# A change to a kernel

A Trainium2 kernel in Tile. Each change is traced through the code before it is run; then its result is given, and at the end why.

## The inputs

From the reference program:

~~~python
kernel_name = 'mk_gnn_preln_d2_gnn_r8_7d0ddf'
~~~

The reference program's inputs, by name, type and shape:

~~~text
x: float32 [1250, 1024]
src: int32 [41250]
dst: int32 [41250]
edge_type_2: int32 [41250]
L0_gnn_ln_weight: float32 [1024]
L0_gnn_W_rel: float32 [2, 1024, 286]
L0_gnn_W_root: float32 [1024, 286]
L0_gnn_conv_bias: float32 [286]
L0_gnn_wo_weight: float32 [286, 1024]
L1_gnn_W: float32 [1024, 1024]
L1_gnn_a: float32 [1, 2048]
~~~

## The kernel

This version passes the check below. Parts that the changes do not touch are left out, as marked.

~~~python
from contextlib import ExitStack
import concourse.bass as bass
import concourse.tile as tile
from concourse import mybir
from concourse.masks import make_identity
from concourse._compat import with_exitstack
F32 = mybir.dt.float32
F16 = mybir.dt.float16
BF16 = mybir.dt.bfloat16
I32 = mybir.dt.int32
U16 = mybir.dt.uint16
AF = mybir.ActivationFunctionType
ALU = mybir.AluOpType
AX = mybir.AxisListType
PSUM = bass.MemoryType.PSUM
def _bcast_rows(ap, n_part, width, offset=0):
    return bass.AP(tensor=ap.tensor, offset=ap.offset + offset, ap=[[0, n_part], [1, width]])
F32R = mybir.dt.float32r
N = 1250
T = 10
ROWS = [min(128, N - t * 128) for t in range(T)]
PE_ = 125
J = 3
GE = J * PE_
NG = 110
W = 16
NPAD = 1280
def general_arm(tc, out_ctx, x, src, dst, etype, ln_w, w_rel, w_root, conv_bias, wo, w_gat, a_gat, out,
                ident, ones, eps5, eps6, const, wt, xs_full, cnt_raw):
    nc = tc.nc
    ctx = out_ctx
    N, D = x.shape
    E = src.shape[0]
    F = w_root.shape[1]
    P = 125
    T = N // P
    NCH = E // P
    QP = 110
    J = NCH // QP
    U = 8
    KD = D // 128
# ... lines 42 to 45 left out
    xs = [t_[:P] for t_ in xs_full]
    cnt = cnt_raw.bitcast(U16)[:P, :T * 2 * N].rearrange("p (t r n) -> p t r n", t=T, r=2)
    lnw = const.tile([128, KD], F32, name="lnw_g")
    bias = const.tile([P, F], F32, name="bias_g")
    wpool_ctx = ExitStack()
    wo_p = wpool_ctx.enter_context(tc.tile_pool(name="wo_p", bufs=1, side="right"))
    wcat = [w[:, :3 * F] for w in wt]
    wo_sb = wo_p.tile([128, 3, D], F32, name="wo_g")
    with ExitStack() as ec:
        ep = ec.enter_context(tc.tile_pool(name="ep", bufs=1))
        eraw = ep.tile([QP, 3, J * P], I32, name="eraw")
        for i, (a, eng) in enumerate(((dst, nc.sync), (src, nc.scalar), (etype, nc.gpsimd))):
            eng.dma_start(eraw[:, i, :], a.rearrange("(q e) -> q e", q=QP))
        lnw_row = ep.tile([KD, 128], F32, name="lnw_row")
# ... lines 60 to 68 left out
        dstf = ep.tile([QP, J, P], F32, name="dstf")
# ... lines 70 to 76 left out
        meta = ep.tile([P, NCH + U, 2], F32, name="meta")
        nc.vector.memset(meta[:, NCH:, :], -4.0 * N)
        nodes = ep.tile([P, N], F16, name="nodes")
        nc.gpsimd.iota(nodes, pattern=[[1, N]], base=0, channel_multiplier=0,
                       allow_small_or_imprecise_dtypes=True)
        keys = ep.tile([P, T, 2, 128], F16, name="keys")
        nc.gpsimd.iota(keys, pattern=[[P, T], [N, 2], [1, 128]], base=-N, channel_multiplier=0,
                       allow_small_or_imprecise_dtypes=True)
        first_node = ep.tile([QP, T, J], F32, name="first_node")
        nc.gpsimd.iota(first_node, pattern=[[P, T], [0, J]], base=0, channel_multiplier=0,
                       allow_small_or_imprecise_dtypes=True)
        chunk_no = ep.tile([QP, J], F32, name="chunk_no")
        nc.gpsimd.iota(chunk_no, pattern=[[1, J]], base=1, channel_multiplier=J,
                       allow_small_or_imprecise_dtypes=True)
# ... lines 91 to 108 left out
        with tc.tile_pool(name="eps", bufs=2, space=PSUM) as eps:
            for i in range(2):
                for j in range(J):
                    pt = eps.tile([128, 128], F32, name="pt")
# ... lines 113 to 116 left out
            pt = eps.tile([128, 128], F32, name="pt")
# ... lines 118 to 120 left out
            pt = eps.tile([128, 128], F32, name="pt")
# ... lines 122 to 127 left out
            pt = eps.tile([128, 128], F32, name="pt")
# ... lines 129 to 140 left out
        for t in range(T):
# ... lines 142 to 144 left out
            end = nc.values_load(bounds[:, 1, t:t + 1], min_val=0, max_val=NCH)
# ... lines 146 to 161 left out
    yh = ctx.enter_context(tc.tile_pool(name="yh", bufs=1))
    ps = ctx.enter_context(tc.tile_pool(name="ps", bufs=2, space=PSUM))
    sm = ctx.enter_context(tc.tile_pool(name="sm", bufs=4))
    def small(name):
        return sm.tile([P, 1], F32, name=name)
    def norm_relu(work, xt):
# ... lines 168 to 172 left out
        rstd = small("rstd")
        nc.scalar.activation(rstd, mv[:, 1:2], AF.Sqrt, bias=eps5[:P], scale=1.0)
        nc.vector.reciprocal(rstd, rstd)
        nmr = small("nmr")
        nc.vector.scalar_tensor_tensor(nmr, mv[:, 0:1], -1.0, rstd, op0=ALU.mult, op1=ALU.mult)
        h = work.tile([P, D], F32, name="h")
        nc.scalar.activation(h, xt, AF.Relu, bias=nmr, scale=rstd)
# ... lines 180 to 183 left out
            pt = ps.tile([128, 4, 128], F32, name="tp", bufs=4)
# ... lines 185 to 201 left out
    with tc.tile_pool(name="work1", bufs=1) as work:
        def norms(t, _):
            h = norm_relu(work, xs[t])
            sq = work.tile([P, D], F32, name="sq", bufs=1)
            ssq = small("ssq")
            nc.scalar.activation(sq, h, AF.Square, accum_out=ssq)
            rms = small("rms")
            nc.scalar.activation(rms, ssq, AF.Sqrt, bias=eps6[:P], scale=1.0 / D)
            nc.vector.reciprocal(rms, rms)
            nc.gpsimd.tensor_add(xs[t], xs[t], h)
            return h, rms
        def turn(t, kept):
            h, rms = kept
            return transposed(work, h, lnw), rms
        def products(t, kept):
            hT, rms = kept
            py = ps.tile([P, 2, 512], F32, name="mm")
            for n in range(2):
                for k in range(KD):
                    nc.tensor.matmul(py[:, n, :HALF], hT[:, k, :], wcat[k][:, n * HALF:(n + 1) * HALF],
                                     start=(k == 0), stop=(k == KD - 1))
            y = yh.tile([P, WY], F32, name=f"y{t}", tag=f"yh{t}")
            ys[t] = y
            nc.vector.scalar_tensor_tensor(y[:, :F], py[:, 0, :F], rms, bias, op0=ALU.mult, op1=ALU.add)
            nc.vector.tensor_scalar(y[:, F:HALF], py[:, 0, F:HALF], rms, None, op0=ALU.mult)
            nc.scalar.activation(y[:, HALF:2 * F], py[:, 1, :2 * F - HALF], AF.Copy, scale=rms)
            nc.scalar.activation(y[:, 2 * F + 1:3 * F + 1], py[:, 1, 2 * F - HALF:HALF], AF.Copy, scale=rms)
# ... lines 229 to 231 left out
    wg = wt
    for k in range(KD):
        nc.sync.dma_start(wg[k], w_gat[k * 128:(k + 1) * 128, :])
    with tc.tile_pool(name="work2", bufs=1) as work:
        def by_src(t, _):
            both = []
            for r in range(2):
                cf = work.tile([P, N], F32, name="cf", bufs=1)
                nc.gpsimd.tensor_copy(cf, cnt[:, t, r, :])
                cs = work.tile([P, T, P], F32, name=f"cs{r}")
                for g0 in range(0, T, 4):
                    n = min(4, T - g0)
                    pt = ps.tile([128, 4, 128], F32, name="tp", bufs=4)
                    for i in range(n):
                        s = g0 + i
                        nc.tensor.transpose(pt[:P, i, :P], cf[:, s * P:(s + 1) * P], ident[:P, :P])
                    nc.scalar.activation(cs[:, g0:g0 + n, :], pt[:P, :n, :P], AF.Copy)
                both.append(cs)
            return both
        def means(t, both):
            pm = ps.tile([P, 2, 512], F32, name="mm")
            for r, cs in enumerate(both):
# ... lines 254 to 258 left out
            for r in range(2):
                inv = small("inv")
                nc.vector.tensor_scalar_max(inv, pm[:, r, F:F + 1], 1.0)
                nc.vector.reciprocal(inv, inv)
                nc.vector.scalar_tensor_tensor(o, pm[:, r, :F], inv, ys[t][:, :F] if r == 0 else o,
                                               op0=ALU.mult, op1=ALU.add)
# ... lines 265 to 268 left out
            nc.vector.scalar_tensor_tensor(o, o, 0.0, ex, op0=ALU.max, op1=ALU.add)
            return o
        def way_back(t, o):
            pt = ps.tile([128, 4, 128], F32, name="tp", bufs=4)
            for i, (f0, f1) in enumerate(FB):
                nc.tensor.transpose(pt[:f1 - f0, i, :P], o[:, f0:f1], ident[:P, :P])
# ... lines 275 to 277 left out
            po = ps.tile([P, 2, 512], F32, name="mm")
            for n in range(2):
                for i, (f0, f1) in enumerate(FB):
                    nc.tensor.matmul(po[:, n, :], oT[:f1 - f0, i, :],
                                     wo_sb[:f1 - f0, i, n * 512:(n + 1) * 512],
                                     start=(i == 0), stop=(i == 2))
            nc.vector.tensor_add(xs[t], xs[t], po.rearrange("p a b -> p (a b)"))
        in_stages(by_src, means, way_back)
    hs = {}
    n_al = const.tile([P, T], F32, name="n_al")
    n_ar = const.tile([P, T], F32, name="n_ar")
    with tc.tile_pool(name="work3", bufs=1) as work:
        a_sb = work.tile([P, 2, D], F32, name="a_sb", bufs=1)
        nc.scalar.dma_start(a_sb.rearrange("p a d -> p (a d)"), _bcast_rows(a_gat, P, 2 * D))
        def product(t, hT):
            ph = ps.tile([P, 2, 512], F32, name="mm")
            for n in range(2):
                for k in range(KD):
                    nc.tensor.matmul(ph[:, n, :], hT[:, k, :], wg[k][:, n * 512:(n + 1) * 512],
                                     start=(k == 0), stop=(k == KD - 1))
            hg = yh.tile([P, D], F32, name=f"h{t}", tag=f"yh{t}")
            hs[t] = hg
            nc.scalar.activation(hg, ph.rearrange("p a b -> p (a b)"), AF.Copy)
            for i, acc in enumerate((n_al, n_ar)):
                scr = work.tile([P, D], F32, name="scr", bufs=1)
                nc.vector.scalar_tensor_tensor(scr, hg, -1.0, a_sb[:, i, :], op0=ALU.mult, op1=ALU.mult,
                                               accum_out=acc[:, t:t + 1])
        in_stages(lambda t, _: norm_relu(work, xs[t]), lambda t, h: transposed(work, h, None), product)
    wpool_ctx.close()
    with tc.tile_pool(name="work4", bufs=1) as work:
        rows = work.tile([P, T, P], F32, name="rows", bufs=1)
        for g0 in range(0, T, 4):
            n = min(4, T - g0)
            pt = ps.tile([128, 4, 128], F32, name="tp", bufs=4)
            for i in range(n):
                nc.tensor.transpose(pt[:P, i, :P], n_al[:, g0 + i:g0 + i + 1].to_broadcast([P, P]),
                                    ident[:P, :P])
            nc.vector.tensor_copy(rows[:, g0:g0 + n, :], pt[:P, :n, :P])
        def weights(s, _):
            cols = slice(s * P, (s + 1) * P)
            c = work.tile([P, T, P], F32, name="c")
            nc.vector.tensor_tensor(c, cnt[:, :, 0, cols], cnt[:, :, 1, cols], ALU.add)
            z = work.tile([P, T, P], F32, name="z")
            nc.vector.tensor_tensor(z, rows[:, s:s + 1, :].to_broadcast([P, T, P]),
                                    n_ar[:, :, None].to_broadcast([P, T, P]), ALU.add)
            nc.vector.scalar_tensor_tensor(z, z, 0.1, z, op0=ALU.mult, op1=ALU.min)
            nc.vector.scalar_tensor_tensor(z, c, 1e30, z, op0=ALU.mult, op1=ALU.min)
# ... lines 325 to 327 left out
        def sums(s, c):
            pp = ps.tile([P, 2, 512], F32, name="mm")
            prs = ps.tile([128, 4, 128], F32, name="tp", bufs=4)
            for t in range(T):
                st, sp = t == 0, t == T - 1
                nc.tensor.matmul(prs[:P, 0, 0:1], c[:, t, :], ones[:P], start=st, stop=sp)
                for n in range(2):
                    nc.tensor.matmul(pp[:, n, :], c[:, t, :], hs[t][:, n * 512:(n + 1) * 512],
                                     start=st, stop=sp)
            inv = small("inv")
            nc.vector.tensor_scalar_add(inv, prs[:P, 0, 0:1], 1e-5)
            nc.vector.reciprocal(inv, inv)
            hp = work.tile([P, D], F32, name="hp")
            nc.vector.tensor_scalar(hp, pp.rearrange("p a b -> p (a b)"), inv, None, op0=ALU.mult)
            ex = work.tile([P, D], F32, name="ex")
            nc.vector.tensor_scalar_min(ex, hp, 0.0)
            nc.scalar.activation(ex, ex, AF.Exp)
            nc.vector.scalar_tensor_tensor(ex, ex, -1.0, xs[s], op0=ALU.add, op1=ALU.add)
# ... lines 346 to 354 stand in the diff
    KD = D // 128
    HF = F // 2
    FB = [(0, 128), (128, 256)]
    cnt = cnt_raw.rearrange("p (h r n) -> p h r n", h=T, r=2)
    cnt_w = cnt_raw.rearrange("p (c n) -> p c n", n=NPAD)
    yh = ctx.enter_context(tc.tile_pool(name="yh", bufs=1))
    ps = ctx.enter_context(tc.tile_pool(name="ps", bufs=2, space=PSUM))
    sm = ctx.enter_context(tc.tile_pool(name="sm", bufs=4))
    def small(name):
        return sm.tile([128, 1], F32, name=name)
    def bank(name, dtype=F32):
        return ps.tile([128, 4, 128], dtype, name=name, tag="tp", bufs=3)
    def own_bank(name):
        return ps.tile([128, 4, 128], F32, name=name, tag="own", bufs=1)
    def norm_relu(work, xt, n):
        st = sm.tile([128, 2, 6], F32, name="st")
# ... lines 371 to 374 left out
        rstd = small("rstd")
        nc.scalar.activation(rstd[:n], mv[:n, 1:2], AF.Sqrt, bias=eps5[:n], scale=1.0)
        nc.vector.reciprocal(rstd[:n], rstd[:n])
        nmr = small("nmr")
        nc.vector.scalar_tensor_tensor(nmr[:n], mv[:n, 0:1], -1.0, rstd[:n], op0=ALU.mult, op1=ALU.mult)
        h = work.tile([128, D], F32, name="h")
        nc.scalar.activation(h[:n], xt[:n], AF.Relu, bias=nmr[:n], scale=rstd[:n])
        return h
    def transposed(work, h, n, turn):
        hT = work.tile([128, KD, 128], F32, name="hT", bufs=2)
        for g in range(KD // 4):
            pt = bank("tp")
            for i in range(4):
                k = 4 * g + i
                nc.tensor.transpose(pt[:, i, :n], h[:n, k * 128:(k + 1) * 128], ident[:n, :n])
            o = hT[:, 4 * g:4 * g + 4, :n]
            if (g + turn) % 2 == 0:
                nc.scalar.activation(o, pt[:, :, :n], AF.Copy)
            else:
                nc.vector.tensor_copy(o, pt[:, :, :n])
        return hT
# ... lines 396 to 401 stand in the diff
        los = {}
        def low_hots(q):
            los[q // 2] = hot.tile([PE_, 128, 2 * J], BF16, name="lo", bufs=2)
            nc.vector.tensor_tensor(
                los[q // 2], iota_lo,
                lows[:, q:q + 2, :].rearrange("p q j -> p (q j)")[:, None, :].to_broadcast([PE_, 128, 2 * J]),
                ALU.is_equal,
            )
        def carry_hots(q, q1):
            nc.vector.tensor_tensor(hot_ck[:, q:q1], iota_ck[:, None, :].to_broadcast([PE_, q1 - q, 2 * T]),
                                    ck[:, q:q1, None].to_broadcast([PE_, q1 - q, 2 * T]), ALU.is_equal)
        def chunks():
            for q in range(NG):
                if q % 2 == 0 and q // 2 not in los:
                    low_hots(q)
                if q in (10, 40, 75):
                    carry_hots(q, {10: 40, 40: 75, 75: NG}[q])
                acc = (own_bank if q % 4 == 3 else bank)("acc").rearrange("p a b -> p (a b)")
                a3 = acc[:, :2 * T * W].rearrange("p (c w) -> p c w", w=W)
                if q:
                    last = los[(q - 1) // 2][:, :, ((q - 1) % 2) * J + J - 1]
                    carry = (a3[:, :, 0:1], last, hot_ck[:, q - 1, :, None])
                for j in range(J):
                    key = hot.tile([PE_, 2 * T * W], BF16, name="key")
                    nc.vector.tensor_scalar(key, iota_key, keys[:, q, j:j + 1], None, op0=ALU.is_equal)
                    nc.tensor.matmul(acc[:, :2 * T * W], los[q // 2][:, :, (q % 2) * J + j], key, start=(j == 0),
                                     stop=(j == J - 1))
# ... lines 429 to 435 stand in the diff
        chunk = chunks()
        def some(n):
            for _ in range(n):
                next(chunk, None)
        hs_, hTs, rmss, sts, mvs, rstds, pys, rests_ = {}, {}, {}, {}, {}, {}, {}, {}
        def statistics(t, i):
            n = ROWS[t]
            if i == 0:
                sts[t] = sm.tile([128, 2, 6], F32, name="st")
            nc.vector.bn_stats(sts[t][:n, i, :], xs[t][:n, i * 512:(i + 1) * 512])
            if i == 1:
                mvs[t] = mv = sm.tile([128, 2], F32, name="mv")
                nc.vector.bn_aggr(mv[:n], sts.pop(t)[:n])
                rstds[t] = rstd = small("rstd")
                nc.scalar.activation(rstd[:n], mv[:n, 1:2], AF.Sqrt, bias=eps5[:n], scale=1.0)
        def norm(t):
            n, mv, rstd = ROWS[t], mvs.pop(t), rstds.pop(t)
            nc.vector.reciprocal(rstd[:n], rstd[:n])
# ... lines 454 to 460 stand in the diff
            ssq = small("ssq")
            nc.scalar.activation(sq[:n], hs_[t][:n], AF.Square, accum_out=ssq[:n])
            rmss[t] = rms = small("rms")
            nc.scalar.activation(rms[:n], ssq[:n], AF.Sqrt, bias=eps6[:n], scale=1.0 / D)
        def turn(t, g):
            if g == 0:
                hTs[t] = work.tile([128, KD, 128], F32, name="hT", bufs=2), []
            n, pt = ROWS[t], bank("tp")
            hTs[t][1].append(pt)
            for i in range(4):
                k = 4 * g + i
                nc.tensor.transpose(pt[:, i, :n], hs_[t][:n, k * 128:(k + 1) * 128], ident[:n, :n])
        def scaled(t, g):
# ... lines 474 to 480 stand in the diff
        def residual(t):
            n = ROWS[t]
            nc.gpsimd.dma_start(xs[t][:n], hs_.pop(t)[:n], accum_op=ALU.add)
        def first_part(t):
            n, py = ROWS[t], pys[t]
            nc.vector.reciprocal(rmss[t][:n], rmss[t][:n])
            rms = rmss[t]
            y = yh.tile([128, F + 3 * (F + 2)], F32, name=f"y{t}", tag=f"yh{t}")
            y0, yb = y[:, :F], y[:, F:].bitcast(BF16).rearrange("p (s r f) -> p s r f", s=3, r=2)
            y0s[t], ybs[t] = y0, yb
            nc.vector.scalar_tensor_tensor(
                y0[:n].rearrange("p (a b) -> p a b", a=2), py[:n, :, F:F + HF], rms[:n],
                bias[:n].rearrange("p (a b) -> p a b", a=2), op0=ALU.mult, op1=ALU.add,
            )
            nc.scalar.activation(yb[:n, 0, :, :F], py[:n, :, :F], AF.Copy, scale=rms[:n])
            nc.gpsimd.memset(yb[:n, 0, :, F:F + 1], 1.0)
        def second_part(t):
            n, py, yb, rms = ROWS[t], pys.pop(t), ybs[t], rmss.pop(t)
            rest = work.tile([128, D], F32, name="rest", tag="rest", bufs=1)[:, :2 * F].rearrange("p (r f) -> p r f", r=2)
            rests_[t] = rest
            nc.vector.scalar_tensor_tensor(rest[:n], py[:n, :, :F], rms[:n], yb[:n, 0, :, :F],
                                           op0=ALU.mult, op1=ALU.subtract)
            nc.scalar.activation(yb[:n, 1, :, :F], rest[:n], AF.Copy)
# ... lines 504 to 526 stand in the diff
                    elif i == 7:
                        second_part(t - 1)
                    elif i == 10:
# ... lines 530 to 541 stand in the diff
                    elif i == 11:
                        norm(t + 2)
                    elif i == 13:
                        square(t + 2)
                if t + 1 < T:
                    if i in (8, 10):
                        turn(t + 1, i // 10)
                    elif i == 9:
                        scaled(t + 1, 0)
                    elif i == 12:
# ... lines 552 to 558 stand in the diff
            part(T - 1)
    wg = wt
    H = D // 2
    w2 = [w.rearrange("p (h c) -> p h c", h=2) for w in wg]
    for k in range(KD):
        nc.sync.dma_start(w2[k][:, :, :H], w_gat[k * 128:(k + 1) * 128, :].rearrange("p (h c) -> p h c", h=2))
    work = ctx.enter_context(tc.tile_pool(name="work2", bufs=1))
    def long_tile(name):
        return work.tile([128, T * 128], F32, name=name, tag="z", bufs=2)
    def turned(name):
        return work.tile([128, KD, 128], F32, name=name, tag="hT", bufs=2)
    wo_of = [long_tile("wo")[:, :D], long_tile("wo")[:, :D]]
    for (f0, f1), w in zip(FB, wo_of):
        nc.scalar.dma_start(w, wo[f0:f1, :])
    FR = F - 256
    rest_w = work.tile([128, D], F32, name="rest_w", tag="h")
    nc.gpsimd.memset(rest_w, 0.0)
    for i in range(4):
        nc.scalar.dma_start(rest_w[32 * i:32 * i + FR], wo[256:F, :])
    high_w = turned("high_w").rearrange("p k n -> p (k n)")
    nc.vector.tensor_scalar(high_w.bitcast(I32), rest_w.bitcast(I32), -4096, None, op0=ALU.bitwise_and)
    wo4 = work.tile([128, D], F32R, name="wo4")
    nc.vector.tensor_copy(wo4, high_w)
    for i in (1, 3):
        p = slice(32 * i, 32 * i + 32)
        nc.vector.tensor_tensor(wo4[p], rest_w[p], high_w[p], ALU.subtract)
    rests = [meta[:, D + 128 * i:D + 128 * i + 128].rearrange("p (a b) -> p a b", a=4) for i in range(2)]
    nc.gpsimd.memset(meta[:, D:D + 256], 0.0)
    os2 = [meta[:, 288 * i:288 * i + F] for i in range(2)]
    a_of = [turned("a").rearrange("p k n -> p (k n)") for _ in range(2)]
    for i in range(2):
        nc.scalar.dma_start(a_of[i], _bcast_rows(a_gat, 128, D, offset=i * D))
    def score_columns(k):
        for i in range(2):
            scr = work.tile([128, D], F32, name="scr", tag="h")
            nc.vector.scalar_tensor_tensor(scr.rearrange("p (h c) -> p h c", h=2), w2[k][:, :, :H], -1.0,
                                           a_of[i].rearrange("p (h c) -> p h c", h=2), op0=ALU.mult,
                                           op1=ALU.mult, accum_out=w2[k][:, i, H:])
    def means(t):
        n = ROWS[t]
        pm = ps.tile([128, 2, 512], F32, name="mm")
        for r in range(2):
            for h in range(T):
                k = ROWS[h]
                for s in range(3):
                    f = F + 1 if s == 0 else F
                    nc.tensor.matmul(pm[:n, r, :f], cnt[:k, h, r, t * 128:t * 128 + n],
# ... lines 606 to 608 left out
        for r in range(2):
            inv = small("inv")
            nc.vector.tensor_scalar_max(inv[:n], pm[:n, r, F:F + 1], 1.0)
            nc.vector.reciprocal(inv[:n], inv[:n])
            nc.vector.scalar_tensor_tensor(o[:n], pm[:n, r, :F], inv[:n], y0s[t][:n] if r == 0 else o[:n],
                                           op0=ALU.mult, op1=ALU.add)
        ex = bias
# ... lines 616 to 618 left out
        nc.vector.scalar_tensor_tensor(o[:n], o[:n], 0.0, ex[:n], op0=ALU.max, op1=ALU.add)
        return o
    copied = {}
    def turn_back(t, o):
        n = ROWS[t]
        pt = bank("tp")
        r = rests[t % 2]
        last = o[:n, None, 256:F].to_broadcast([n, 2, FR])
        nc.vector.tensor_scalar(r[:n, :2, :FR].bitcast(I32), last.bitcast(I32), -4096, None,
                                op0=ALU.bitwise_and)
        nc.vector.tensor_tensor(r[:n, 2:, :FR], last, r[:n, :2, :FR], ALU.subtract)
        for i, a in enumerate((o[:n, :128], o[:n, 128:256], r[:n].rearrange("p a b -> p (a b)"))):
            nc.tensor.transpose(pt[:, i, :n], a, ident[:n, :n])
        oT = meta[:, 576:832].rearrange("p (a b) -> p a b", a=2)
# ... lines 633 to 636 left out
    def way_back(t, turned_o):
        n = ROWS[t]
        oT, rT = turned_o
        po = ps.tile([128, 2, 512], F32, name="mm")
        for c in range(2):
            cs = slice(c * 512, (c + 1) * 512)
            for i in range(2):
                nc.tensor.matmul(po[:n, c, :], oT[:, i, :n], wo_of[i][:, cs], start=(i == 0), stop=False)
            nc.tensor.matmul(po[:n, c, :], rT[:, :n], wo4[:, cs], start=False, stop=True)
        nc.vector.tensor_add(xs[t][:n], xs[t][:n], po[:n].rearrange("p a b -> p (a b)"))
    CUTS = [(0, 342), (342, 684), (684, D + 2)]
    hs = {}
    score = const.tile([128, 2, T], F32, name="score")
    nc.vector.memset(score, 0.0)
    n_al, n_ar = score[:, 0, :], score[:, 1, :]
    rows = meta[:, D + 2:D + 2 + T * 128].rearrange("p (t n) -> p t n", t=T)
    def three(name):
        pp = ps.tile([128, 2, 512], F32, name="mm")
        return pp, bank(name).rearrange("p a b -> p (a b)")
    def new_h(t):
        hg = yh.tile([128, D + 2], F32, name=f"h{t}", tag=f"yh{t}")
        hs[t] = hg
        return hg.rearrange("p (h c) -> p h c", h=2)
    def scores(t):
        n = ROWS[t]
# ... lines 662 to 664 left out
    def product(t, hT):
        n = ROWS[t]
        pp, p3 = three("p3")
        for i, (c0, c1) in enumerate(CUTS):
            o = pp[:n, i, :c1 - c0] if i < 2 else p3[:n, :c1 - c0]
            for k in range(KD):
                nc.tensor.matmul(o, hT[:, k, :n], wg[k][:, c0:c1], start=(k == 0), stop=(k == KD - 1))
        new_h(t)
        hg = hs[t]
        nc.scalar.activation(hg[:n, :684].rearrange("p (a b) -> p a b", a=2), pp[:n, :, :342], AF.Copy)
        nc.vector.tensor_copy(hg[:n, 684:], p3[:n, :342])
        scores(t)
    slots = [cnt[:, s, 0, :D + 2].bitcast(F32) for s in range(T)] + [meta[:, :H + 1], meta[:, H + 1:D + 2]]
    t1s, t2s, t4s = slots[0:4], slots[4:8], slots[8:12]
    KH = KD // 2
    w11, w12 = ([w2[k][:, i, :] for k in range(KH)] for i in range(2))
    w21, w22 = ([w2[KH + k][:, i, :] for k in range(KH)] for i in range(2))
    def weight_sums(k):
        nc.vector.tensor_tensor(t1s[k], w12[k], w11[k], ALU.subtract)
        nc.vector.tensor_tensor(t2s[k], w22[k], t1s[k], ALU.subtract)
        nc.vector.tensor_tensor(t4s[k], w21[k], t2s[k], ALU.subtract)
    def last_weight_sums():
        for k in range(KH):
            nc.vector.tensor_tensor(w12[k], w22[k], w12[k], ALU.subtract)
    pairs, units = {}, {}
    def turn_first(i):
        p = pairs[i] = dict(a1=turned("a1"))
        h = hs_.pop(2 * i)
        for g in range(2):
            pt = bank("tp")
            for k in range(4):
                c = 4 * g + k
                nc.tensor.transpose(pt[:, k, :], h[:, c * 128:(c + 1) * 128], ident)
            if g == 0:
                nc.scalar.activation(p["a1"][:, :4, :], pt, AF.Copy)
# ... lines 700 to 768 left out
        pt = bank("tp")
# ... lines 770 to 776 left out
    def weights(s, t0, t1):
# ... lines 778 to 784 left out
        nc.vector.scalar_tensor_tensor(z, c, 1e30, z, op0=ALU.mult, op1=ALU.min)
        nc.scalar.activation(z, z, AF.Exp)
        nc.vector.tensor_mul(z, c, z)
    def finish(s, inv, parts):
        n = ROWS[s]
        low, high = wt[s % 2], wt[2 + s % 2]
        for p, c0, c1 in parts:
            shape = dict(a=p.shape[1]) if len(p.shape) == 3 else None
            lo, hi = low[:n, c0:c1], high[:n, c0:c1]
            if shape:
                lo, hi = (v.rearrange("p (a b) -> p a b", **shape) for v in (lo, hi))
            nc.vector.tensor_scalar(lo, p, inv[:n], 0.0, op0=ALU.mult, op1=ALU.min)
            nc.scalar.activation(hi, p, AF.Relu, scale=inv[:n])
        lo, hi = low[:n, :D + 1], high[:n, :D + 1]
        low, high = (v[:n].rearrange("p (h c) -> p h c", h=2)[:, :, :H] for v in (low, high))
        nc.scalar.activation(lo, lo, AF.Exp)
        nc.gpsimd.tensor_add(high, high, xs[s][:n].rearrange("p (h c) -> p h c", h=2))
        nc.vector.scalar_tensor_tensor(lo, lo, -1.0, hi, op0=ALU.add, op1=ALU.add)
        nc.sync.dma_start(out[s * 128:s * 128 + n, :].rearrange("p (h c) -> p h c", h=2), low)
    def finish_last(s, inv, p, h0, h1, c0, c1):
        n = ROWS[s]
        lo, hi = (w[:n].rearrange("p (h c) -> p h c", h=2)[:, h0:h1, c0:c1] for w in (wt[s % 2], wt[2 + s % 2]))
        nc.vector.tensor_scalar(lo, p, inv[:n], 0.0, op0=ALU.mult, op1=ALU.min)
        nc.scalar.activation(lo, lo, AF.Exp)
        nc.vector.tensor_scalar(hi, p, inv[:n], 0.0, op0=ALU.mult, op1=ALU.max)
        nc.vector.tensor_add(hi, hi, xs[s][:n].rearrange("p (h c) -> p h c", h=2)[:, h0:h1, c0:c1])
        nc.vector.scalar_tensor_tensor(lo, lo, -1.0, hi, op0=ALU.add, op1=ALU.add)
        nc.sync.dma_start(out[s * 128:s * 128 + n, :].rearrange("p (h c) -> p h c", h=2)[:, h0:h1, c0:c1], lo)
    def sums(s):
        n = ROWS[s]
        z = zs.pop(s)
        def inverse(rowsum):
            inv = small("inv")
# ... lines 818 to 820 left out
        if s < T - 1:
            pp, p3 = three("p3")
            for t in range(T):
                for i, (c0, c1) in enumerate(CUTS):
                    c1 = min(c1, D + 1)
                    o = pp[:n, i, :c1 - c0] if i < 2 else p3[:n, :c1 - c0]
                    nc.tensor.matmul(o, z[:ROWS[t], t, :n], hs[t][:ROWS[t], c0:c1], start=(t == 0),
                                     stop=(t == T - 1))
            finish(s, inverse(pp[:n, 1, H - 342:H - 341]), [(pp[:n, :, :342], 0, 684), (p3[:n, :341], 684, D + 1)])
        else:
            QH = 384
            for i, (h0, h1, c0, c1) in enumerate([(1, 2, 0, QH), (0, 1, 0, QH), (0, 2, QH, H)]):
                p = bank("p3").rearrange("p a b -> p (a b)")
                o = p[:n, :QH + 1] if i == 0 else p[:n, :(h1 - h0) * (c1 - c0)]
                for t in range(T):
                    h = hs[t][:ROWS[t]]
                    cols = h[:, H:H + 1 + QH] if i == 0 else h.rearrange("p (h c) -> p h c", h=2)[:, h0:h1, c0:c1]
                    nc.tensor.matmul(o, z[:ROWS[t], t, :n], cols, start=(t == 0), stop=(t == T - 1))
# ... lines 839 to 843 left out
    def norm(t):
        hs_[t] = norm_relu(work, xs[t], ROWS[t])
    def turn(t):
        hTs[t] = transposed(work, hs_.pop(t), ROWS[t], 0)
    hs_ = {}
    for i in range(T):
        os_[i] = means(i)
        if 0 < i <= KD:
# ... lines 852 to 856 left out
        if i == KD:
# ... lines 858 to 882 left out
    for (i, j), after in zip(order, order[1:] + [None]):
# ... lines 884 to 891 left out
        if after:
            p1(*after)
# ... lines 894 to 897 left out
        if j == 1:
            if after:
# ... lines 900 to 908 left out
    for s in range(T):
        if s >= 1 and s + 1 < T:
            weights(s + 1, 0, T)
        sums(s)
@with_exitstack
def gnn_kernel(
    ctx: ExitStack,
    tc: tile.TileContext,
    x: bass.AP,
    src: bass.AP,
    dst: bass.AP,
    etype: bass.AP,
    ln_w: bass.AP,
    w_rel: bass.AP,
    w_root: bass.AP,
    conv_bias: bass.AP,
# ... lines 925 to 954 stand in the diff
    lows = parts[1].bitcast(F16).rearrange("p (q j) -> p q j", j=J)
# ... lines 956 to 1065 stand in the diff
    import concourse.tile as _tile
# ... lines 1067 to 1074 stand in the diff
    for i, (shape, dtype) in enumerate(_OUTS):
        dt = _mybir.dt.from_np(_np.dtype(dtype))
        args.append(nc.dram_tensor(f"out_{i}_dram", shape, dt, kind="ExternalOutput").ap())
    with _tile.TileContext(nc) as tc:
        gnn_kernel(tc, *args)
    r = _run(nc, [arrays], core_ids=[0])
    got = tuple(r.results[0][f"out_{i}_dram"] for i in range(len(_OUTS)))
    return got[0]
~~~

## The check

Each version is built for the chip and then run in the instruction-level simulator with its race detector on. The run must end, and the outputs must be finite and agree with the reference within bounds. A version can fail by a data race, a semaphore race, a deadlock, NaN or inf, wrong values, a read of memory that it has not written, or a refusal by the build. The simulator fills memory that was never written with NaN and refuses most reads of bytes that still belong to an earlier tile. Tile gives a tile its slot at its first write; tiles of one tag take their slots in the order in which the code first writes them, while other ready work may be reordered; a deadlock over slots is found when the kernel is built.

## Change 1, to the kernel above

~~~diff
--- before.py
+++ after.py
@@ -346,9 +346,9 @@
             nc.vector.scalar_tensor_tensor(ex, hp, 0.0, ex, op0=ALU.max, op1=ALU.add)
             nc.sync.dma_start(out[s * P:(s + 1) * P, :], ex)
         in_stages(weights, sums)
-def fast_arm(tc, ctx, w_root, conv_bias, wo, w_gat, a_gat, out,
+def fast_arm(tc, ctx, edges, firsts, w_root, conv_bias, wo, w_gat, a_gat, out,
              ident, eps5, eps6, lnw, const, wt, wcat, bias, xs, cnt_raw,
-             meta, keys, lows, hot_ck, ck, bases, iota_lo, iota_key, iota_ck):
+             meta, keys, lows, hot_ck, ck, n_odd, iota_lo, iota_key, iota_ck):
     nc = tc.nc
     D = w_gat.shape[0]
     F = w_root.shape[1]
@@ -396,6 +396,12 @@
     y0s, ybs = {}, {}
     with ExitStack() as c1:
         hot = c1.enter_context(tc.tile_pool(name="hot", bufs=5))
+        room = [yh.tile([128, F + 3 * (F + 2)], F32, name=f"room{t}", tag=f"yh{t}") for t in (9, 8, 7)]
+        raw = room[0][:PE_, :3 * NG * J].bitcast(I32).rearrange("p (i q j) -> p i q j", i=3, j=J)
+        nc.scalar.dma_start(raw, edges)
+        first = room[2][:PE_, :NG].bitcast(I32)
+        nc.scalar.dma_start(first, _bcast_rows(firsts, PE_, NG))
+        nc.scalar.dma_start(bias, _bcast_rows(conv_bias, 128, F))
         work = c1.enter_context(tc.tile_pool(name="work1", bufs=2))
         c1.enter_context(tc.manual_schedule(
             engines={mybir.EngineType.PE, mybir.EngineType.DVE, mybir.EngineType.Activation}))
@@ -429,7 +435,7 @@
                     if q and j == 0:
                         nc.tensor.matmul(*carry, start=False, stop=False)
                     if j == J - 1:
-                        b = nc.values_load(bases[0:1, q:q + 1], engines=[mybir.EngineType.Activation],
+                        b = nc.values_load(first[0:1, q:q + 1], engines=[mybir.EngineType.Activation],
                                            min_val=0, max_val=N - 1)
                         nc.scalar.activation(cnt_w[:, :, bass.ds(b, W)], a3, AF.Copy)
                     yield
@@ -454,7 +460,9 @@
             nmr = small("nmr")
             nc.vector.scalar_tensor_tensor(nmr[:n], mv[:n, 0:1], -1.0, rstd[:n], op0=ALU.mult, op1=ALU.mult)
             hs_[t] = h = work.tile([128, D], F32, name="h")
-            nc.scalar.activation(h[:n], xs[t][:n], AF.Relu, bias=nmr[:n], scale=rstd[:n])
+            for i in range(1 if t else 2):
+                c = slice(0, D) if t else slice(i * 512, i * 512 + 512)
+                nc.scalar.activation(h[:n, c], xs[t][:n, c], AF.Relu, bias=nmr[:n], scale=rstd[:n])
         def square(t):
             n = ROWS[t]
             sq = work.tile([128, D], F32, name="sq", tag="rest", bufs=1)
@@ -474,7 +482,7 @@
             n, (hT, pts) = ROWS[t], hTs[t]
             for i in range(4):
                 k = 4 * g + i
-                if g == 0:
+                if g == (t == 0):
                     nc.scalar.activation(hT[:, k, :n], pts[g][:, i, :n], AF.Copy, scale=lnw[:, k:k + 1])
                 else:
                     nc.vector.tensor_scalar(hT[:, k, :n], pts[g][:, i, :n], lnw[:, k:k + 1], None, op0=ALU.mult)
@@ -504,23 +512,51 @@
         def third_part(t):
             n, rest, yb = ROWS[t], rests_.pop(t), ybs[t]
             nc.vector.tensor_tensor(yb[:n, 2, :, :F], rest[:n], yb[:n, 1, :, :F], ALU.subtract)
+        tile_of = room[1][:PE_, :NG * J].bitcast(I32).rearrange("p (q j) -> p q j", j=J)
+        block, d = (room[1][:PE_, i * NG * J:(i + 1) * NG * J].rearrange("p (q j) -> p q j", j=J) for i in (1, 2))
+        step, firstf, limit, over = (room[2][:PE_, a * NG:b * NG] for a, b in ((1, 2), (2, 3), (3, 6), (6, 9)))
+        limit, over = (v.rearrange("p (q j) -> p q j", j=J) for v in (limit, over))
+        nc.gpsimd.tensor_copy(firstf, first)
+        nc.gpsimd.tensor_tensor(step[:, :NG - 1], firstf[:, 1:], firstf[:, :NG - 1], ALU.subtract)
+        nc.gpsimd.tensor_scalar(step[:, NG - 1:], firstf[:, NG - 1:], -1.0, float(N), op0=ALU.mult, op1=ALU.add)
+        for j in range(J):
+            nc.gpsimd.tensor_scalar(limit[:, :, j], step, -1.0 if j < J - 1 else 0.0, W - 1.0,
+                                    op0=ALU.add, op1=ALU.min)
         for i in range(2):
             statistics(0, i)
-        low_hots(0)
-        carry_hots(0, 10)
+        nc.vector.tensor_scalar(tile_of, raw[:, 0], 7, None, op0=ALU.logical_shift_right)
         norm(0)
-        some(4)
+        nc.vector.scalar_tensor_tensor(block, tile_of, 2.0, raw[:, 1], op0=ALU.mult, op1=ALU.add)
+        nc.vector.tensor_tensor(d, raw[:, 2], first[:, :, None].to_broadcast([PE_, NG, J]), ALU.subtract)
+        nc.vector.scalar_tensor_tensor(keys, block, float(W), d, op0=ALU.mult, op1=ALU.add)
         for g in range(2):
             turn(0, g)
         scaled(0, 0)
-        some(1)
+        nc.vector.scalar_tensor_tensor(lows, tile_of, -128.0, raw[:, 0], op0=ALU.mult, op1=ALU.add)
         scaled(0, 1)
-        done, ahead = 5, 5
+        low_hots(0)
+        def carried():
+            nc.vector.tensor_tensor(ck, d[:, :, J - 1], step, ALU.is_equal)
+            nc.vector.scalar_tensor_tensor(ck, block[:, :, J - 1], 1.0, ck, op0=ALU.add, op1=ALU.mult)
+            carry_hots(0, 10)
+        def count_over():
+            nc.vector.tensor_tensor(over, d, limit, ALU.subtract)
+            nc.vector.scalar_tensor_tensor(over, d, -1.0, over, op0=ALU.mult, op1=ALU.max)
+            nc.vector.scalar_tensor_tensor(over[:, :, 0], step, -float(W), over[:, :, 0], op0=ALU.add, op1=ALU.max)
+            nc.vector.tensor_tensor(over[:, 0, 0:1], over[:, 0, 0:1], firstf[:, 0:1], ALU.max)
+            worst = small("worst")
+            nc.vector.memset(worst, 0.0)
+            nc.vector.tensor_reduce(worst[:PE_], over, AX.XY, ALU.max)
+            pt = bank("tp")
+            nc.tensor.transpose(pt[:1, 0, :], worst, ident)
+            nc.vector.tensor_reduce(worst[:1], pt[:1, 0, :], AX.X, ALU.max)
+            nc.vector.tensor_scalar_max(n_odd, worst[:1], 0.0)
+        done, ahead, late = 0, 0, 2
         SK = 2 * KD
         for t in range(T):
             pys[t] = ps.tile([128, 2, 512], F32, name="mm")
             for i in range(SK):
-                r, k = divmod(i, KD)
+                r, k = divmod(i, KD) if t else (i % 2, i // 2)
                 if t:
                     if i == 3:
                         first_part(t - 1)
@@ -530,12 +566,16 @@
                         third_part(t - 1)
                 if i == 6:
                     residual(t)
-                if t == 0 and i in (1, 2):
-                    statistics(1, i - 1)
                 if t == 0 and i == 3:
+                    carried()
+                if t == 0 and i in (5, 6):
+                    statistics(1, i - 5)
+                if t == 0 and i == 7:
                     norm(1)
-                if t == 0 and i in (5, 7):
-                    square(i // 6)
+                if t == 0 and i in (5, 12):
+                    square(i // 9)
+                if t == 1 and i == 1:
+                    count_over()
                 if t + 2 < T:
                     if i in (6, 9):
                         statistics(t + 2, (i - 6) // 3)
@@ -552,7 +592,7 @@
                         scaled(t + 1, 1)
                 nc.tensor.matmul(pys[t][:ROWS[t], r, :F + HF], hTs[t][0][:, k, :ROWS[t]], wcat[k][:, r, :],
                                  start=(k == 0), stop=(k == KD - 1))
-                want = min(NG * J, ahead + -(-(NG * J - ahead) * (t * SK + i + 1) // (T * SK - 6)))
+                want = min(NG * J, -(-NG * J * max(t * SK + i + 1 - late, 0) // (T * SK - 6 - late)))
                 some(want - done)
                 done = max(done, want)
         for part in (first_part, second_part, third_part):
@@ -925,30 +965,48 @@
     wo: bass.AP,
     w_gat: bass.AP,
     a_gat: bass.AP,
+    edges: bass.AP,
+    firsts: bass.AP,
+    w_cat: bass.AP,
+    lnw_cols: bass.AP,
     out: bass.AP,
 ):
     nc = tc.nc
     D = x.shape[1]
     F = w_root.shape[1]
-    HF = F // 2
     KD = D // 128
-    assert x.shape[0] == N and NG * GE == src.shape[0] and HF * 2 == F
+    assert x.shape[0] == N and NG * GE == src.shape[0] and F % 2 == 0
     const = ctx.enter_context(tc.tile_pool(name="const", bufs=1))
     big = ctx.enter_context(tc.tile_pool(name="big", bufs=1))
-    ident = const.tile([128, 128], F32, name="ident")
-    make_identity(nc, ident)
-    ones = const.tile([128, 1], F32, name="ones")
-    nc.vector.memset(ones, 1.0)
+    xs = [big.tile([128, D], F32, name=f"x{t}", tag=f"x{t}") for t in range(T)]
+    cnt_raw = big.tile([128, 2 * T * NPAD], F16, name="cnt")
+    wt = [big.tile([128, D + 2], F32, name=f"w{k}") for k in range(KD)]
+    wcat = [w[:, :3 * F].rearrange("p (r f) -> p r f", r=2) for w in wt]
+    def load_x(t):
+        nc.sync.dma_start(xs[t][:ROWS[t]], x[t * 128:t * 128 + ROWS[t], :])
+    load_x(0)
+    for k in range(KD):
+        nc.sync.dma_start(wt[k][:, :3 * F], w_cat[k * 128:(k + 1) * 128, :])
+        if k == 3:
+            load_x(1)
+    for t in range(2, T):
+        load_x(t)
     eps5 = const.tile([128, 1], F32, name="eps5")
     nc.vector.memset(eps5, 1e-5)
     eps6 = const.tile([128, 1], F32, name="eps6")
     nc.vector.memset(eps6, 1e-6)
+    ones = const.tile([128, 1], F32, name="ones")
+    nc.vector.memset(ones, 1.0)
     lnw = const.tile([128, KD], F32, name="lnw")
     nc.scalar.activation(lnw[:, 0:1], eps5, AF.Sqrt)
+    nc.scalar.dma_start(lnw, lnw_cols)
     bias = const.tile([128, F], F32, name="bias")
+    ident = const.tile([128, 128], F32, name="ident")
+    make_identity(nc, ident)
+    n_odd = const.tile([1, 1], I32, name="n_odd")
     meta = const.tile([128, 2376], F32, name="meta")
     parts, at = [], 0
-    for size in (NG * J, NG * J // 2, NG * T, 3 * 128, T * W, T, NG, NG + 1):
+    for size in (NG * J, NG * J // 2, NG * T, 3 * 128, T * W, T, NG):
         parts.append(meta[:PE_, at:at + size])
         at += size
     keys = parts[0].rearrange("p (q j) -> p q j", j=J)
@@ -956,110 +1014,35 @@
     hot_ck = parts[2].bitcast(BF16).rearrange("p (q c) -> p q c", c=2 * T)
     iota_lo = parts[3].bitcast(F16).rearrange("p (l j) -> p l j", j=2 * J)
     iota_key, iota_ck, ck = parts[4].bitcast(F16), parts[5].bitcast(F16), parts[6]
-    info = parts[7][0:1].bitcast(I32)
-    xs = [big.tile([128, D], F32, name=f"x{t}", tag=f"x{t}") for t in range(T)]
-    cnt_raw = big.tile([128, 2 * T * NPAD], F16, name="cnt")
-    wt = [big.tile([128, D + 2], F32, name=f"w{k}") for k in range(KD)]
-    wcat = [w[:, :3 * F].rearrange("p (r f) -> p r f", r=2) for w in wt]
-    with ExitStack() as ec:
-        ep = ec.enter_context(tc.tile_pool(name="ep", bufs=1))
-        eps = ec.enter_context(tc.tile_pool(name="eps", bufs=2, space=PSUM))
-        eraw = ep.tile([NG, 3, GE], I32, name="eraw")
-        for i, (a, eng) in enumerate(((dst, nc.sync), (src, nc.scalar), (etype, nc.gpsimd))):
-            eng.dma_start(eraw[:, i, :], a.rearrange("(q e) -> q e", q=NG))
-        lnw_row = ep.tile([KD, 128], F32, name="lnw_row")
-        nc.scalar.dma_start(lnw_row, ln_w.rearrange("(k p) -> k p", p=128))
-        nc.scalar.dma_start(bias, _bcast_rows(conv_bias, 128, F))
-        def load_x(t):
-            nc.sync.dma_start(xs[t][:ROWS[t]], x[t * 128:t * 128 + ROWS[t], :])
-        load_x(0)
-        for k in range(KD):
-            ks = slice(k * 128, (k + 1) * 128)
-            nc.sync.dma_start(wcat[k][:, :, :F], w_rel[:, ks, :].rearrange("r p f -> p r f"))
-            nc.sync.dma_start(wcat[k][:, :, F:], w_root[ks, :].rearrange("p (r f) -> p r f", r=2))
-            if k == 3:
-                load_x(1)
-        for t in range(2, T):
-            load_x(t)
-        nc.gpsimd.iota(iota_lo, pattern=[[1, 128], [0, 2 * J]], base=0, channel_multiplier=0,
-                       allow_small_or_imprecise_dtypes=True)
-        nc.gpsimd.iota(iota_key, pattern=[[1, 2 * T * W]], base=0, channel_multiplier=0,
-                       allow_small_or_imprecise_dtypes=True)
-        nc.gpsimd.iota(iota_ck, pattern=[[1, 2 * T]], base=1, channel_multiplier=0,
-                       allow_small_or_imprecise_dtypes=True)
-        nc.gpsimd.memset(cnt_raw.rearrange("p (c n) -> p c n", n=NPAD)[:, :, N:], 0.0)
-        end = ep.tile([NG, 1], F32, name="end")
-        nc.vector.tensor_scalar(end, ident[:NG, NG - 1:NG], N - 4096.0, 4096.0, op0=ALU.mult, op1=ALU.add)
-        dstf = ep.tile([NG, GE], F32, name="dstf")
-        nc.vector.tensor_copy(dstf, eraw[:, 0, :])
-        first = ep.tile([NG, 1], F32, name="first")
-        nc.vector.tensor_reduce(first, dstf, AX.X, ALU.min)
-        below = ep.tile([NG, 1], F32, name="below")
-        nc.vector.tensor_scalar_add(below, first, -4096.0)
-        pn = eps.tile([128, 1], F32, name="pn", bufs=1)
-        nc.tensor.matmul(pn[:NG], ident[:NG, 1:NG + 1], below, start=True, stop=True)
-        last = ep.tile([NG, 1], F32, name="last")
-        nc.vector.tensor_reduce(last, dstf, AX.X, ALU.max)
-        last2 = ep.tile([NG, 1], F32, name="last2")
-        nc.vector.tensor_reduce(last2, dstf[:, :GE - PE_], AX.X, ALU.max)
-        after = ep.tile([NG, 1], F32, name="after")
-        nc.vector.tensor_tensor(after, pn[:NG], end, ALU.add)
-        step = ep.tile([NG, 1], F32, name="step")
-        nc.vector.tensor_tensor(step, after, first, ALU.subtract)
-        odd = ep.tile([NG, 1], F32, name="odd")
-        nc.vector.tensor_scalar(odd, last, first, float(W), op0=ALU.subtract, op1=ALU.is_ge)
-        nc.vector.scalar_tensor_tensor(odd, step, float(W), odd, op0=ALU.is_gt, op1=ALU.add)
-        nc.vector.scalar_tensor_tensor(odd, last, after, odd, op0=ALU.is_gt, op1=ALU.add)
-        nc.vector.scalar_tensor_tensor(odd, last2, after, odd, op0=ALU.is_ge, op1=ALU.add)
-        pf = eps.tile([1, 128], F32, name="pf", bufs=1)
-        nc.tensor.transpose(pf[:, :NG], first, ident[:NG, :NG])
-        po = eps.tile([1, 1], F32, name="po", bufs=1)
-        nc.tensor.matmul(po, odd, ones[:NG], start=True, stop=True)
-        nc.vector.tensor_copy(info[:, :NG], pf[:, :NG])
-        info_f = ep.tile([1, 1], F32, name="info_f")
-        nc.vector.tensor_copy(info_f, pf[:, 0:1])
-        nc.vector.tensor_tensor(info[:, NG:], po, info_f, ALU.add)
-        tile_of = ep.tile([NG, GE], I32, name="tile_of")
-        nc.vector.tensor_scalar(tile_of, eraw[:, 1, :], 7, None, op0=ALU.logical_shift_right)
-        low_i = ep.tile([NG, GE], I32, name="low_i")
-        nc.vector.tensor_scalar(low_i, eraw[:, 1, :], 127, None, op0=ALU.bitwise_and)
-        low_f = ep.tile([NG, GE], F32, name="low_f")
-        nc.scalar.activation(low_f, low_i, AF.Copy)
-        block = ep.tile([NG, GE], F32, name="block")
-        nc.vector.scalar_tensor_tensor(block, tile_of, 2.0, eraw[:, 2, :], op0=ALU.mult, op1=ALU.add)
-        nc.vector.tensor_scalar(dstf, dstf, first, None, op0=ALU.subtract)
-        key = ep.tile([NG, GE], F32, name="key")
-        nc.vector.scalar_tensor_tensor(key, block, float(W), dstf, op0=ALU.mult, op1=ALU.add)
-        nc.vector.tensor_scalar_add(block[:, GE - PE_:], block[:, GE - PE_:], 1.0)
-        carry = ep.tile([NG, PE_], F32, name="carry")
-        nc.vector.scalar_tensor_tensor(carry, dstf[:, GE - PE_:], step, block[:, GE - PE_:],
-                                       op0=ALU.is_equal, op1=ALU.mult)
-        for a, to in ((key, keys), (low_f, lows)):
-            pt = eps.tile([128, J, 128], F32, name="pt")
-            for j in range(J):
-                nc.tensor.transpose(pt[:PE_, j, :NG], a[:, j * PE_:(j + 1) * PE_], ident[:NG, :NG])
-            if to is keys:
-                nc.vector.tensor_copy(to.rearrange("p q j -> p j q"), pt[:PE_, :, :NG])
-            else:
-                nc.scalar.activation(to.rearrange("p q j -> p j q"), pt[:PE_, :, :NG], AF.Copy)
-        pt = eps.tile([128, J, 128], F32, name="pt")
-        nc.tensor.transpose(pt[:PE_, 0, :NG], carry, ident[:NG, :NG])
-        nc.scalar.activation(ck, pt[:PE_, 0, :NG], AF.Copy)
-        pw = eps.tile([128, J, 128], F32, name="pt")
-        nc.tensor.transpose(pw[:, 0, :KD], lnw_row, ident[:KD, :KD])
-        nc.scalar.activation(lnw, pw[:, 0, :KD], AF.Copy)
-    n_odd = nc.values_load(info[0:1, NG:NG + 1], min_val=0, max_val=4 * NG + N)
-    with tc.If(n_odd == 0) as which:
-        with ExitStack() as arm:
-            fast_arm(tc, arm, w_root, conv_bias, wo, w_gat, a_gat, out, ident, eps5, eps6, lnw, const,
-                     wt, wcat, bias, xs, cnt_raw, meta, keys, lows, hot_ck, ck, info, iota_lo, iota_key, iota_ck)
-    with which.Else():
+    nc.gpsimd.iota(iota_key, pattern=[[1, 2 * T * W]], base=0, channel_multiplier=0,
+                   allow_small_or_imprecise_dtypes=True)
+    nc.gpsimd.iota(iota_lo, pattern=[[1, 128], [0, 2 * J]], base=0, channel_multiplier=0,
+                   allow_small_or_imprecise_dtypes=True)
+    nc.gpsimd.iota(iota_ck, pattern=[[1, 2 * T]], base=1, channel_multiplier=0,
+                   allow_small_or_imprecise_dtypes=True)
+    nc.gpsimd.memset(cnt_raw.rearrange("p (c n) -> p c n", n=NPAD)[:, :, N:], 0.0)
+    with ExitStack() as arm:
+        fast_arm(tc, arm, edges, firsts, w_root, conv_bias, wo, w_gat, a_gat, out, ident, eps5, eps6, lnw, const,
+                 wt, wcat, bias, xs, cnt_raw, meta, keys, lows, hot_ck, ck, n_odd, iota_lo, iota_key, iota_ck)
+    odd = nc.values_load(n_odd, min_val=0, max_val=8192)
+    with tc.If(odd > 0):
         with ExitStack() as arm:
             general_arm(tc, arm, x, src, dst, etype, ln_w, w_rel, w_root, conv_bias, wo, w_gat, a_gat, out,
                         ident, ones, eps5, eps6, const, [w[:, :D] for w in wt], xs, cnt_raw)
 _INS = ['x', 'src', 'dst', 'edge_type_2', 'L0_gnn_ln_weight', 'L0_gnn_W_rel', 'L0_gnn_W_root',
         'L0_gnn_conv_bias', 'L0_gnn_wo_weight', 'L1_gnn_W', 'L1_gnn_a']
 _OUTS = [((1250, 1024), 'float32')]
+def _laid_out(inputs):
+    import numpy as _np
+    lists = _np.stack([inputs['src'], inputs['edge_type_2'], inputs['dst']])
+    rel, root = inputs['L0_gnn_W_rel'], inputs['L0_gnn_W_root']
+    half = root.shape[1] // 2
+    return {
+        'edges': lists.reshape(3, NG, J, PE_).transpose(3, 0, 1, 2),
+        'firsts': inputs['dst'][::GE],
+        'w_cat': _np.concatenate([rel[0], root[:, :half], rel[1], root[:, half:]], axis=1),
+        'lnw_cols': inputs['L0_gnn_ln_weight'].reshape(-1, 128).T,
+    }
 def kernel(**inputs):
     import numpy as _np
     import concourse.bacc as _bacc
@@ -1067,8 +1050,10 @@
     from concourse import mybir as _mybir
     from concourse.bass_utils import run_bass_kernel_spmd as _run
     nc = _bacc.Bacc("TRN2", target_bir_lowering=False, num_devices=1)
+    inputs = {name: _np.asarray(inputs[name]) for name in _INS}
+    inputs.update(_laid_out(inputs))
     arrays, args = {}, []
-    for name in _INS:
+    for name in inputs:
         a = _np.ascontiguousarray(inputs[name])
         arrays[f"in_{name}_dram"] = a
         args.append(nc.dram_tensor(f"in_{name}_dram", a.shape, _mybir.dt.from_np(a.dtype), kind="ExternalInput").ap())
~~~

### Trace

1. Inventory of the diff, in order.
- `fast_arm` signature: adds `edges, firsts`, replaces `bases` by `n_odd`.
- Prologue of the `c1` block: three tiles `room{t}` in pool `yh`, with tags `yh9`, `yh8`, `yh7`. DMAs fill `raw`, `first` and `bias` from the scalar queue.
- `chunks`: `values_load` now reads `first[0:1, q:q + 1]`.
- `norm`: the Relu of tile 0 is split into two halves.
- `scaled`: the engine choice is swapped for t = 0.
- Setup: Pool computes `firstf`, `step`, `limit`; DVE computes `tile_of`, `block`, `d`, `keys`, `lows`, then `ck`. `count_over` writes `n_odd`.
- Main loop: `late = 2`, a new `want`, a new r/k order at t = 0, and moved `statistics`, `norm`, `square`.
- `gnn_kernel`: new inputs, direct loads, the `ep` block removed, the general arm run after the fast one under `tc.If(odd > 0)`.
- Host: `_laid_out` builds the four extra arrays.

2. Shapes of the new views. D = 1024 because the code cuts into two 512-wide halves, so KD = 8 and SK = 16. `raw` takes 3·330 = 990 words of a tile of F + 3(F+2) = 4F + 6 words. F exceeds 256, since `FR = F - 256` is used as a width, so the tile has more than 1030 words. `block, d` end at word 990 and `over` ends at 9·110 = 990. All three fit.

3. Host layout. `lists` is (src, etype, dst), reshaped (3,110,3,125) and transposed to (125,3,110,3). It matches `raw`'s axes p, i, q, j. `raw[:, 0]` is src, `raw[:, 1]` is type, `raw[:, 2]` is dst. `firsts = dst[::375]` has 110 entries. `w_cat` concatenates rel0, root-left, rel1, root-right, which equals the old (r, f) arrangement. The numbers agree.

4. Could `carry` read `hot_ck` before `carried()` writes it? At t = 0, x = i + 1. For i = 2, want = ceil(330·1/152) = 3: three yields, all of q = 0. For i = 3, `carried()` is issued first and want = ceil(660/152) = 5, so q = 1 starts after it. Columns 0 to 9 are covered by then, and the carry for q = 1 uses column 0. Closed by `if t == 0 and i == 3`.

5. The t = 0 order. `r, k = (i % 2, i // 2)` visits both halves of `py` alternately, each half being its own 2 KiB bank, with `start=(k == 0)` once per half. No group clears another's bits. `square(0)` at i = 5 precedes `residual(0)` at i = 6, which pops `hs_[0]`. `norm(1)` at i = 7 precedes `turn(1, 0)` at 8 and `square(1)` at 12. `first_part(0)` comes at t = 1, i = 3, after `rmss[0]` exists. Nothing pops early.

6. Who writes `ck`, `keys`, `lows` now? The removed transposes did. The DVE setup lines write `keys` and `lows` before `low_hots(0)` and the first `key`; `carried()` writes `ck`. Pool writes only SBUF through `firstf`, `step`, `limit`, so no Pool operand is in PSUM. `worst` is memset over 128 partitions before its transpose. Each read has its writer.

7. Lifetimes of the three rooms. The loop `for t in (9, 8, 7)` gives `room[0]` tag `yh9`, `room[1]` tag `yh8`, `room[2]` tag `yh7`. The pool was made with `bufs=1`, so each tag has one slot, and `y9`, `y8`, `y7` from `tag=f"yh{t}"` must take those same slots. A slot is free only after every accessor of the earlier tile.
- `room[0]`: last read by the `lows` line, long before `first_part(9)`, which runs after the loop. Fine.
- `room[1]`: `tile_of`, `block`, `d` are last read by `count_over` at t = 1, i = 1. `y8` is first written at t = 9, i = 3. Fine.
- `room[2]`: holds `firstf`, `step`, `limit`, `over`, and also `first`.

8. Is `first` dead before `y7` is written? `first` is read by `nc.values_load(first[0:1, q:q + 1], engines=[Activation])` in every chunk q, on item 3q + 3 of the generator. `y7` is first written by `first_part(t - 1)` with t = 8 at `if i == 3`. The items issued by then come from t = 8, i = 2: x = 131, want = ceil(330·129/152) = ceil(280.07) = 281. Loads for q = 0 to 92 are issued (93·3 = 279). Seventeen loads, q = 93 to 109, remain. want reaches 330 only at x = 154, which is t = 9, i = 9.

9. Following that to the engines. `c1.enter_context(tc.manual_schedule(...))` names PE, DVE and Activation, so their queues keep the written order.
- DVE: the `scalar_tensor_tensor` into `y0` of `y7` needs slot `yh7`, therefore the release of `room2`, therefore the Activation loads for q = 93 to 109.
- Activation: `nc.scalar.activation(yb[:n, 0, ...])` of the same `first_part(7)` stands before those loads and needs the same slot.
- DVE also has to make the `key` tiles for q = 93 onward after the blocked instruction; the matmuls and the count copy of those chunks wait on them.
The later loads stand behind an instruction that waits for them. The cycle has no dependence on timing.

10. Could a reorder break it? Pool may be reordered, but Pool's `memset(yb...)` in `first_part(7)` is also a write of `y7` and needs the same release. The registers are loaded on Activation, inside the manually ordered set. Nothing copies `first` elsewhere, and the old `bases` in `meta` is gone from this path. No printed line ends the `room2` lifetime earlier.

11. Remaining places. `n_odd` lies in `const`, is written by `tensor_scalar_max` at t = 1 and read after the fast arm. The reload of `xs` for the general arm is in left-out lines; it matters only if `odd > 0`. `bias` is filled before `first_part(0)` and reused as `ex` later. No earlier failure appears.

12. Weighing. The `yh7` slot cycle is certain on every schedule and is found while slots are assigned, before any simulated value exists. The forecast is a deadlock over slot `yh7`: `y7` waits for `room2`, whose last readers are queued behind it.

Verdict before the run: it deadlocks (chance of passing: 4 in 100).

### Result

The version deadlocked.

~~~text
DeadlockException: Deadlock detected!
Tile y7_2871 (needed by I-2874, InstMemset from kernel.py::504) is waiting for a slot of tag 'yh7' of pool 'yh' (bufs=1); all of that tag's slots are held by room7_133.
If the tiles on a line above must be live at the same time, raise bufs= for their tag or give some of them another tag.
  line 1063, in kernel: with _tile.TileContext(nc) as tc:
~~~

## Trying a fix

Steps 8 and 9 found it: 'room7_133' is `room[2]`, holding `first`, and I-2874 is the Pool `memset` of `y7_2871`. The room with `first` needs the slot whose y comes after every load. Only `yh9` qualifies; `raw` can take `yh7`.

~~~diff
--- before.py
+++ after.py
@@ -397,5 +397,5 @@
     with ExitStack() as c1:
         hot = c1.enter_context(tc.tile_pool(name="hot", bufs=5))
-        room = [yh.tile([128, F + 3 * (F + 2)], F32, name=f"room{t}", tag=f"yh{t}") for t in (9, 8, 7)]
+        room = [yh.tile([128, F + 3 * (F + 2)], F32, name=f"room{t}", tag=f"yh{t}") for t in (7, 8, 9)]
         raw = room[0][:PE_, :3 * NG * J].bitcast(I32).rearrange("p (i q j) -> p i q j", i=3, j=J)
         nc.scalar.dma_start(raw, edges)
~~~

`want` reaches 330 at t = 9, i = 9, so every load of `first` precedes `first_part(9)`, the first writer of `y9`. `raw` is dead before the loop, long before `y7`; `yh8` is unchanged, and all sizes stay equal. What remains is a fault hidden behind the deadlock, in the last stages or the conditional general arm, whose lines are partly left out. A pass is likely. Chance of passing: 87 in 100.

The patched version passed the check.

The pass bears out the cause and the swap of `room7` and `room9`; it was not run on a chip, and it does not show whether the general arm ran. The patch cures the fault and keeps the whole change: `y9` comes after every load in the code anyway, and `raw` is read before the loop. Another place for `first`, not tried here, is `meta`, whose parts take 2259 of 2376 words, so that its 110 words would fit.

## Why change 1 failed

The deciding rule comes from the code and the check's account of slots: a later tile takes its slot at its first write, and a single-slot tag is free only after the last access, read or write, to its earlier tile. Before the change the offsets lay in `info`, a part of `meta` in pool `const`, so no `y` tile waited for the loads of `bases`.

On a chip. The build stops while the instructions are being ordered, so no program exists and nothing reaches a chip.

The trace in hindsight. The forecast was right. Step 8 decided it, by comparing the loads of `first` with the first write of `y7`; step 9 turned this into a cycle, and step 10 also named the Pool memset that the message reports. One detail of step 9 is off: items 280 and 281 had already made two of the three `key` tiles of q = 93, so its last one and those of q = 94 onward stand behind the blocked DVE instruction. What steps 9, 10 and 12 call `room2` is `room[2]`, the tile named `room7`. Step 7 is off in a detail too: of `tile_of`, `block` and `d`, `count_over` reads only `d`; `tile_of` is last read by the `lows` line and `block` by `carried()`. Its finding for `room[1]` is unaffected.

The deadlock settled nothing about the values. The patched version's pass does: with the slots exchanged, the outputs agree with the reference for the inputs of the check. Step 11 left the reload of `xs` open because those lines are left out, and the pass does not show whether that path ran.

To carry over. When scratch borrows a single-slot tag that a later tile also uses, find the last access to every view of the scratch, including per-iteration `values_load` calls. Compare it with the later tile's first write in the manual order of the engines.
